# Hand-over from the on-chip adjacency build to the chunked neighbour sums that share its PSUM banks

A Trainium2 kernel in raw Bass, reviewed for correctness before it was run.

## The reference

~~~python
import numpy as np
import jax
import jax.numpy as jnp
def _softmax(x, axis=-1):
    return jax.nn.softmax(x, axis=axis)
def _gelu(x):
    return jax.nn.gelu(x, approximate=True)
def _silu(x):
    return jax.nn.silu(x)
def _sigmoid(x):
    return jax.nn.sigmoid(x)
def _layernorm(x, axis=-1, eps=1e-05):
    m = jnp.mean(x, axis=axis, keepdims=True)
    v = jnp.var(x, axis=axis, keepdims=True)
    return (x - m) / jnp.sqrt(v + eps)
def _scatter_add(tgt, idx, src, axis=0):
    return tgt.at[idx].add(src)
def _segment_sum(src, seg, n):
    return jax.ops.segment_sum(src, seg, n)
kernel_name = 'mk_gnn_preln_d4_gnn_r32_c1ab6c'
def setup_inputs(seed: int=0):
    np.random.seed(seed)
    _w = jnp.asarray
    def _rec_inputs():
        import jax
        import jax.numpy as jnp
        _gk = jax.random.key(seed)
        x = -0.0003713 + 1 * jax.random.normal(jax.random.fold_in(_gk, 1), (3125, 128), jnp.float32)
        _s = jax.random.randint(jax.random.fold_in(_gk, 2), (50000,), 0, 3125, jnp.int32)
        _d = jax.random.randint(jax.random.fold_in(_gk, 3), (50000,), 0, 3125, jnp.int32)
        _loop = jnp.arange(3125, dtype=jnp.int32)
        src = jnp.concatenate([_s, _d, _loop])
        dst = jnp.concatenate([_d, _s, _loop])
        _o = jnp.argsort(dst, stable=True)
        src = src[_o]
        dst = dst[_o]
        edge_type_8 = jax.random.randint(jax.random.fold_in(_gk, 13), (103125,), 0, 8, jnp.int32)
        return (x, src, dst, edge_type_8)
    x, src, dst, edge_type_8 = _rec_inputs()
    def _L0_gnn_setup():
        import jax, jax.numpy as jnp
        import numpy as np
        N_NODES = 3125
        N_EDGES = 50000
        D_IN = 128
        D_OUT = 128
        EPS = 1e-05
        key = jax.random.key(seed)
        ks = jax.random.split(key, 5)
        x = jax.random.normal(ks[0], (N_NODES, D_IN), dtype=jnp.float32)
        edge_index = jax.random.randint(ks[1], (2, N_EDGES), 0, N_NODES, dtype=jnp.int64)
        scale = 1.0 / np.sqrt(D_IN)
        W_root = jax.random.normal(ks[2], (D_IN, D_OUT), dtype=jnp.float32) * scale
        W_rel = jax.random.normal(ks[3], (D_IN, D_OUT), dtype=jnp.float32) * scale
        b_rel = jax.random.normal(ks[4], (D_OUT,), dtype=jnp.float32) * 0.01
        gamma = jnp.ones((D_OUT,), dtype=jnp.float32)
        beta = jnp.zeros((D_OUT,), dtype=jnp.float32)
        return {'x': x, 'edge_index': edge_index, 'W_root': W_root, 'W_rel': W_rel, 'b_rel': b_rel, 'gamma': gamma, 'beta': beta}
    _L0_gnn_all = _L0_gnn_setup()
    _L0_gnn_in = {k: v for k, v in _L0_gnn_all.items() if k in ('W_root', 'W_rel', 'b_rel', 'gamma', 'beta')}
    del _L0_gnn_all
    def _L1_gnn_setup():
        import jax, jax.numpy as jnp
        import numpy as np
        N_NODES = 50000
        N_EDGES = 25000
        D_IN = 128
        D_HID = 128
        key = jax.random.key(seed)
        ks = jax.random.split(key, 9)
        s_in = 1.0 / np.sqrt(D_IN)
        s_hid = 1.0 / np.sqrt(D_HID)
        return {'x': jax.random.normal(ks[0], (N_NODES, D_IN), dtype=jnp.float32), 'W_self0': jax.random.normal(ks[1], (D_HID, D_IN), dtype=jnp.float32) * s_in, 'W_neigh0': jax.random.normal(ks[2], (D_HID, D_IN), dtype=jnp.float32) * s_in, 'b0': jnp.zeros((D_HID,), dtype=jnp.float32), 'W_self1': jax.random.normal(ks[3], (D_HID, D_HID), dtype=jnp.float32) * s_hid, 'W_neigh1': jax.random.normal(ks[4], (D_HID, D_HID), dtype=jnp.float32) * s_hid, 'b1': jnp.zeros((D_HID,), dtype=jnp.float32), 'edge_src': jax.random.randint(ks[5], (N_EDGES,), 0, N_NODES, dtype=jnp.int32), 'edge_dst': jax.random.randint(ks[6], (N_EDGES,), 0, N_NODES, dtype=jnp.int32)}
    _L1_gnn_all = _L1_gnn_setup()
    _L1_gnn_in = {k: v for k, v in _L1_gnn_all.items() if k in ('W_self0', 'W_neigh0', 'b0', 'W_self1', 'W_neigh1', 'b1')}
    del _L1_gnn_all
    def _L2_gnn_setup():
        import jax, jax.numpy as jnp
        import numpy as np
        N, E, DIM, HEADS = (1250, 20000, 128, 8)
        HD = DIM // HEADS
        NEG_SLOPE = 0.2
        key = jax.random.key(seed)
        ks = jax.random.split(key, 10)
        s = 1.0 / np.sqrt(DIM)
        return {'x': jax.random.normal(ks[0], (N, DIM), dtype=jnp.float32), 'edge_index': jax.random.randint(ks[1], (2, E), 0, N, dtype=jnp.int64), 'W_src': jax.random.normal(ks[2], (DIM, DIM), dtype=jnp.float32) * s, 'b_src': jnp.zeros((DIM,), dtype=jnp.float32), 'W_dst': jax.random.normal(ks[3], (DIM, DIM), dtype=jnp.float32) * s, 'b_dst': jnp.zeros((DIM,), dtype=jnp.float32), 'att': jax.random.normal(ks[4], (HEADS, HD), dtype=jnp.float32) * (1.0 / np.sqrt(HD)), 'bias_out': jnp.zeros((DIM,), dtype=jnp.float32), 'ln_gamma': jnp.ones((DIM,), dtype=jnp.float32), 'ln_beta': jnp.zeros((DIM,), dtype=jnp.float32)}
    _L2_gnn_all = _L2_gnn_setup()
    _L2_gnn_in = {k: v for k, v in _L2_gnn_all.items() if k in ('W_src', 'b_src', 'W_dst', 'b_dst', 'att', 'bias_out', 'ln_gamma', 'ln_beta')}
    del _L2_gnn_all
    def _L3_gnn_setup():
        import jax, jax.numpy as jnp
        import numpy as np
        N_ENT = 3125
        def _rgcn_layer(x, W, SW, b, src, dst, rel):
            xt = jnp.einsum('nd,rde->rne', x, W)
            msg = xt[rel, src]
            agg = jax.ops.segment_sum(msg, dst, num_segments=x.shape[0])
            return jax.nn.relu(agg + x @ SW + b)
        key = jax.random.key(seed)
        ks = jax.random.split(key, 8)
        d, R, E = (128, 8, 18750)
        scale = 1.0 / np.sqrt(d)
        return {'entity_emb': jax.random.normal(ks[0], (N_ENT, d), dtype=jnp.float32), 'w1': jax.random.normal(ks[1], (R, d, d), dtype=jnp.float32) * scale, 'sl1': jax.random.normal(ks[2], (d, d), dtype=jnp.float32) * scale, 'b1': jnp.zeros((d,), dtype=jnp.float32), 'w2': jax.random.normal(ks[3], (R, d, d), dtype=jnp.float32) * scale, 'sl2': jax.random.normal(ks[4], (d, d), dtype=jnp.float32) * scale, 'b2': jnp.zeros((d,), dtype=jnp.float32), 'edge_index': jax.random.randint(ks[5], (2, E), 0, N_ENT, dtype=jnp.int64), 'edge_type': jax.random.randint(ks[6], (E,), 0, R, dtype=jnp.int64)}
    _L3_gnn_all = _L3_gnn_setup()
    _L3_gnn_in = {k: v for k, v in _L3_gnn_all.items() if k in ('w1', 'sl1', 'b1', 'w2', 'sl2', 'b2')}
    del _L3_gnn_all
    return {'x': x, 'src': src, 'dst': dst, 'edge_type_8': edge_type_8, 'L0_gnn_W_root': _L0_gnn_in['W_root'], 'L0_gnn_W_rel': _L0_gnn_in['W_rel'], 'L0_gnn_b_rel': _L0_gnn_in['b_rel'], 'L0_gnn_gamma': _L0_gnn_in['gamma'], 'L0_gnn_beta': _L0_gnn_in['beta'], 'L1_gnn_W_self0': _L1_gnn_in['W_self0'], 'L1_gnn_W_neigh0': _L1_gnn_in['W_neigh0'], 'L1_gnn_b0': _L1_gnn_in['b0'], 'L1_gnn_W_self1': _L1_gnn_in['W_self1'], 'L1_gnn_W_neigh1': _L1_gnn_in['W_neigh1'], 'L1_gnn_b1': _L1_gnn_in['b1'], 'L2_gnn_W_src': _L2_gnn_in['W_src'], 'L2_gnn_b_src': _L2_gnn_in['b_src'], 'L2_gnn_W_dst': _L2_gnn_in['W_dst'], 'L2_gnn_b_dst': _L2_gnn_in['b_dst'], 'L2_gnn_att': _L2_gnn_in['att'], 'L2_gnn_bias_out': _L2_gnn_in['bias_out'], 'L2_gnn_ln_gamma': _L2_gnn_in['ln_gamma'], 'L2_gnn_ln_beta': _L2_gnn_in['ln_beta'], 'L3_gnn_w1': _L3_gnn_in['w1'], 'L3_gnn_sl1': _L3_gnn_in['sl1'], 'L3_gnn_b1': _L3_gnn_in['b1'], 'L3_gnn_w2': _L3_gnn_in['w2'], 'L3_gnn_sl2': _L3_gnn_in['sl2'], 'L3_gnn_b2': _L3_gnn_in['b2']}
def reference(x, src, dst, edge_type_8, L0_gnn_W_root, L0_gnn_W_rel, L0_gnn_b_rel, L0_gnn_gamma, L0_gnn_beta, L1_gnn_W_self0, L1_gnn_W_neigh0, L1_gnn_b0, L1_gnn_W_self1, L1_gnn_W_neigh1, L1_gnn_b1, L2_gnn_W_src, L2_gnn_b_src, L2_gnn_W_dst, L2_gnn_b_dst, L2_gnn_att, L2_gnn_bias_out, L2_gnn_ln_gamma, L2_gnn_ln_beta, L3_gnn_w1, L3_gnn_sl1, L3_gnn_b1, L3_gnn_w2, L3_gnn_sl2, L3_gnn_b2):
    import jax
    import jax.numpy as jnp
    def _L0_gnn_ref(x, edge_index, W_root, W_rel, b_rel, gamma, beta):
        import jax, jax.numpy as jnp
        import numpy as np
        N_NODES = 3125
        N_EDGES = 50000
        D_IN = 128
        D_OUT = 128
        EPS = 1e-05
        src = edge_index[0]
        dst = edge_index[1]
        aggr = jax.ops.segment_sum(x[src], dst, num_segments=x.shape[0])
        h = aggr @ W_rel + b_rel + x @ W_root
        mean = jnp.mean(h, axis=0)
        var = jnp.mean(jnp.square(h - mean), axis=0)
        h_norm = (h - mean) * jax.lax.rsqrt(var + EPS) * gamma + beta
        return jax.nn.relu(h_norm)
    def _L1_gnn_ref(x, W_self0, W_neigh0, b0, W_self1, W_neigh1, b1, edge_src, edge_dst):
        import jax, jax.numpy as jnp
        import numpy as np
        N_NODES = 50000
        N_EDGES = 25000
        D_IN = 128
        D_HID = 128
        N = x.shape[0]
        deg = jax.ops.segment_sum(jnp.ones(edge_dst.shape, dtype=x.dtype), edge_dst, num_segments=N)
        inv_deg = (1.0 / jnp.maximum(deg, 1.0))[:, None]
        def sage_conv(h, W_self, W_neigh, b):
            agg = jax.ops.segment_sum(h[edge_src], edge_dst, num_segments=N) * inv_deg
            return h @ W_self.T + agg @ W_neigh.T + b
        h = jax.nn.relu(sage_conv(x, W_self0, W_neigh0, b0))
        h = sage_conv(h, W_self1, W_neigh1, b1)
        return h
    def _L2_gnn_ref(x, edge_index, W_src, b_src, W_dst, b_dst, att, bias_out, ln_gamma, ln_beta):
        import jax, jax.numpy as jnp
        import numpy as np
        N, E, DIM, HEADS = (1250, 20000, 128, 8)
        HD = DIM // HEADS
        NEG_SLOPE = 0.2
        n = x.shape[0]
        loops = jnp.arange(n, dtype=edge_index.dtype)
        src = jnp.concatenate([edge_index[0], loops])
        dst = jnp.concatenate([edge_index[1], loops])
        xs = (x @ W_src + b_src).reshape(n, HEADS, HD)
        xd = (x @ W_dst + b_dst).reshape(n, HEADS, HD)
        e = xs[src] + xd[dst]
        e = jnp.where(e >= 0, e, NEG_SLOPE * e)
        logits = jnp.einsum('ehc,hc->eh', e, att)
        m = jax.ops.segment_max(logits, dst, num_segments=n)
        ex = jnp.exp(logits - m[dst])
        denom = jax.ops.segment_sum(ex, dst, num_segments=n)
        alpha = ex / denom[dst]
        msg = xs[src] * alpha[:, :, None]
        out = jax.ops.segment_sum(msg, dst, num_segments=n)
        out = out.reshape(n, DIM) + bias_out
        h = out + x
        mu = jnp.mean(h, axis=-1, keepdims=True)
        var = jnp.var(h, axis=-1, keepdims=True)
        h = (h - mu) / jnp.sqrt(var + 1e-05) * ln_gamma + ln_beta
        return jax.nn.gelu(h, approximate=False)
    def _L3_gnn_ref(entity_emb, w1, sl1, b1, w2, sl2, b2, edge_index, edge_type):
        import jax, jax.numpy as jnp
        import numpy as np
        N_ENT = 3125
        def _rgcn_layer(x, W, SW, b, src, dst, rel):
            xt = jnp.einsum('nd,rde->rne', x, W)
            msg = xt[rel, src]
            agg = jax.ops.segment_sum(msg, dst, num_segments=x.shape[0])
            return jax.nn.relu(agg + x @ SW + b)
        src, dst = (edge_index[0], edge_index[1])
        x = _rgcn_layer(entity_emb, w1, sl1, b1, src, dst, edge_type)
        x = _rgcn_layer(x, w2, sl2, b2, src, dst, edge_type)
        return x
    edge_index = jnp.stack([src, dst])
    h = jnp.maximum(_layernorm(x, axis=-1), 0.0)
    x = x + _L0_gnn_ref(h, edge_index, L0_gnn_W_root, L0_gnn_W_rel, L0_gnn_b_rel, L0_gnn_gamma, L0_gnn_beta)
    h = jnp.maximum(_layernorm(x, axis=-1), 0.0)
    x = x + _L1_gnn_ref(h, L1_gnn_W_self0, L1_gnn_W_neigh0, L1_gnn_b0, L1_gnn_W_self1, L1_gnn_W_neigh1, L1_gnn_b1, src, dst)
    h = jnp.maximum(_layernorm(x, axis=-1), 0.0)
    x = x + _L2_gnn_ref(h, edge_index, L2_gnn_W_src, L2_gnn_b_src, L2_gnn_W_dst, L2_gnn_b_dst, L2_gnn_att, L2_gnn_bias_out, L2_gnn_ln_gamma, L2_gnn_ln_beta)
    h = jnp.maximum(_layernorm(x, axis=-1), 0.0)
    x = x + _L3_gnn_ref(h, L3_gnn_w1, L3_gnn_sl1, L3_gnn_b1, L3_gnn_w2, L3_gnn_sl2, L3_gnn_b2, edge_index, edge_type_8)
    return x
_drawn_inputs = setup_inputs
def setup_inputs(seed=0):
    import zlib
    import numpy as np
    out = dict(_drawn_inputs(seed))
    spreads = {'L0_gnn_gamma': (1.0, 0.2),
     'L0_gnn_beta': (0.0, 0.1),
     'L1_gnn_b0': (0.0, 0.1),
     'L1_gnn_b1': (0.0, 0.1),
     'L2_gnn_b_src': (0.0, 0.1),
     'L2_gnn_b_dst': (0.0, 2.0),
     'L2_gnn_bias_out': (0.0, 0.1),
     'L2_gnn_ln_gamma': (1.0, 0.2),
     'L2_gnn_ln_beta': (0.0, 0.1),
     'L3_gnn_b1': (0.0, 0.449),
     'L3_gnn_b2': (0.0, 2.0)}
    factors = {'L0_gnn_b_rel': 64.0, 'L2_gnn_W_dst': 26.407}
    for name, (base, spread) in spreads.items():
        noise = np.random.default_rng([zlib.crc32(name.encode()), seed]).standard_normal(out[name].shape)
        drawn = base * np.exp(spread * noise) if base else spread * noise
        out[name] = jnp.asarray(drawn.astype(out[name].dtype))
    for name, factor in factors.items():
        out[name] = (out[name] * factor).astype(out[name].dtype)
    return out
~~~

## The kernel before

This version failed with a data race:

~~~text
PsumBankConflict: PSUM bank conflict (core 0): Activation READ(sums) and the earlier PE WRITE(sums) both use PSUM bank 4, partitions 0-31, and nothing orders them: the earlier instruction is PE instruction #2499 and engine Activation is only synchronized with PE instructions through #2495. Two engines may not access one 2048-byte PSUM bank within the same 32-partition quadrant at the same time, reads included and whether or not their bytes overlap (here partitions 0-127 on PE and 0-127 on Activation): the bank is one single-ported RAM per partition and the hardware does not arbitrate. On trn2 the NEFF runs to completion and NRT reports TRAINIUM_NC_ERROR_TYPE_PSUM_COLLISION (NRT_EXEC_COMPLETED_WITH_ERR, code 1004), a colliding read can return corrupted data and a colliding Activation or DVE write is mostly dropped; measured for every pairing of a PE write, an Activation read or write and a DVE read or write in one block, clean across quadrants and across banks. Order the two with a semaphore wait, or put them on different banks. (neuron-cc's scheduler fences such pairs, in a pass concourse does not run; Tile serializes the accesses to each PSUM bank.)
Prior Instruction I-16140 :  PE Matmult out=[dt.float32@sums_set+2432:[[4096, 128], [1, 128]]] in=[dt.float32@ident_set:[[128, 128], [1, 128]], dt.float32@H_set+384:[[3200, 128], [1, 128]]] start_tensor_calc=True stop_tensor_calc=True is_transpose=True tile_size=(128, 128) tile_position=(0, 0)  update:S[s_pe]++1
[cut]
~~~

Parts that the change does not touch are left out, as marked.

~~~python
from contextlib import ExitStack
import concourse.bass as bass
from concourse import mybir
F32 = mybir.dt.float32
I32 = mybir.dt.int32
F16 = mybir.dt.float16
B16 = mybir.dt.bfloat16
ALU = mybir.AluOpType
ACT = mybir.ActivationFunctionType
AX = mybir.AxisListType
ENG = mybir.EngineType
P = 128
N = 3125
E = 103125
NT = -(-N // P)
NP = NT * P
LAST = N - (NT - 1) * P
ET = -(-E // P)
U = 13
IT = ET // U
BATCHES = ((0, 3), (3, 7), (7, 10), (10, U))
SPAN = ((0, 7), (7, U))
W = 4096 + P
R = 8
HEADS = 8
HD = P // HEADS
NCH = 8
CH = NP // NCH
EPS = 1e-5
BIG = 1e30
LEAD = 4
STRIDE = 512 - P
BANKS = 8
LASTFIRST = NP - P
HI = NT
WD = 4
CELLS = HI * WD
KT = 7
STEPS_OF = 19
SLOTS = STEPS_OF + 1
EPOCHS = 84
STEPS = EPOCHS * STEPS_OF
QUARTER = STEPS // 4
GROUP = 4
WINDOWS = EPOCHS // GROUP
SPANNED = GROUP * STEPS_OF + 1
CHUNK = 112
CHUNKS = 7
DST = CHUNK * WD
BLOCKS = CHUNK * CHUNKS
assert EPOCHS % GROUP == 0 and STEPS % 4 == 0 and STEPS >= ET + BLOCKS - 1 and KT * P >= BLOCKS
assert BLOCKS * WD >= N and SLOTS % 4 == 0 and SLOTS // 4 * CELLS <= 512
assert ET % U == 0 and ET * P >= E and CH * 4 <= 2048
# ... lines 54 to 81 left out
def build(nc, a, out):
    with ExitStack() as ctx:
        def sem(name):
            return ctx.enter_context(nc.semaphore(name))
        def sb(name, shape, dt=F32):
            return ctx.enter_context(nc.sbuf_tensor(name, shape, dt))
        V = Lane(nc.vector, sem("s_dve"))
        A = Lane(nc.scalar, sem("s_act"))
        T = Lane(nc.tensor, sem("s_pe"))
        G = Lane(nc.gpsimd, sem("s_pool"))
# ... lines 92 to 104 left out
        START = 16
# ... lines 106 to 110 left out
        X = sb("X", [P, NT, P])
        H = sb("H", [P, NT, P])
        HT = sb("HT", [P, NP])
# ... lines 114 to 140 left out
        sums = ctx.enter_context(nc.psum_tensor("sums", [P, BANKS * 512], F32))
        pb = [sums[:, i * 512:(i + 1) * 512] for i in range(BANKS)]
        bank = sums[:, :].rearrange("p (j c) -> p j c", c=512)
        def dram(name, shape):
            return nc.dram_tensor(name, shape, F32, kind="Internal").ap()
# ... lines 146 to 162 left out
        def tmp(stack, name, shape, dt=F32):
            return stack.enter_context(nc.sbuf_tensor(name, shape, dt))
        los = tmp(dense, "edge_lo", [P, EPOCHS, STEPS_OF], F16)
        cells = tmp(dense, "edge_cell", [P, EPOCHS, STEPS_OF], F16)
        iota_lo = tmp(dense, "iota_lo", [P, P, STEPS_OF], F16)
        iota_cell = tmp(dense, "iota_cell", [P, CELLS], F16)
        steprow = tmp(dense, "steprow", [1, EPOCHS, 32], I32)
        epochrow = tmp(dense, "epochrow", [1, WINDOWS, 16], I32)
        windowrow = tmp(dense, "windowrow", [1, WINDOWS], I32)
# ... lines 172 to 191 left out
        inside = below[:, 0:2 * STEPS].bitcast(F32)
        b0 = tmp(early, "epoch_block", [1, EPOCHS])
        nc.sync.wait_ge(*d0z)
        s_tabin = Dma(sem("s_tabin"))
# ... lines 196 to 297 left out
        V.did(V.after().tensor_copy(b0[:, :], bs0[:, :, 0]))
        V.did(V.after().tensor_tensor(jr, bs0, b0[:, :].unsqueeze(2).to_broadcast([1, EPOCHS, STEPS_OF]), ALU.subtract))
        V.did(V.after().tensor_scalar(step, jr, float(SLOTS // 4), None, ALU.is_ge))
        for q in (2, 3):
# ... lines 302 to 376 left out
                m = V.did(nc.vector.tensor_tensor(dst[:, tiles[0]:tiles[-1] + 1, :],
                                                  ps.rearrange("p (t d) -> p t d", d=w), rb, ALU.add))
                return then(tiles, m) if then else m
            return evac
        def plus_own(ps, tiles, m):
            V.after(m)
            m = V.did(nc.vector.tensor_tensor(tiles_of(H, tiles), ps, tiles_of(B1, tiles), ALU.add))
            A.did(A.after(m).activation(tiles_of(H, tiles), tiles_of(H, tiles), ACT.Relu))
            return m
        def bc(col):
            return col.unsqueeze(2).to_broadcast([P, NT, P])
        def normalise(src, dst):
            V.did(V.after().tensor_reduce(st["sum"][:, :], src[:, :, :], AX.X, ALU.add))
            V.did(V.after().tensor_scalar(st["mean"][:, :], st["sum"][:, :], 1.0 / P, None, ALU.mult))
            m = V.did(V.after().tensor_tensor(dst[:, :, :], src[:, :, :], bc(st["mean"][:, :]), ALU.subtract))
            m = A.did(A.after(m).activation(B1[:, :, :], dst[:, :, :], ACT.Square))
            V.did(V.after(m).tensor_reduce(st["var"][:, :], B1[:, :, :], AX.X, ALU.add))
            m = V.did(V.after().tensor_scalar(st["var"][:, :], st["var"][:, :], 1.0 / P, EPS, ALU.mult, ALU.add))
            m = A.did(A.after(m).activation(st["sd"][:, :], st["var"][:, :], ACT.Sqrt))
            return V.did(V.after(m).reciprocal(st["rstd"][:, :], st["sd"][:, :]))
        def pre_norm():
            normalise(X, H)
            return V.did(V.after().scalar_tensor_tensor(out=H[:, :, :], in0=H[:, :, :], scalar=0.0,
                                                        in1=bc(st["rstd"][:, :]), op0=ALU.max, op1=ALU.mult))
        s_tab = Dma(sem("s_tab"))
        def batch_of(k):
            return next(b for b, (lo, hi) in enumerate(BATCHES) if lo <= k < hi)
        def one_hot(k, col):
            return nc.vector.tensor_scalar(hot[:, k, :], iota[:, :], rel[:, bass.ds(col, 1)], None, ALU.is_equal)
        def first_hots():
            for k in range(LEAD):
                one_hot(k, k).then_inc(hot_n, 1)
        def first_nodes(eng, tile):
            row = d0row[0:1, tile // U, 0:U]
            return nc.values_load_multi_w_load_instructions(row, engines=(eng,), min_val=0, max_val=N)[1]
        def add_window(k, i, first, base, mmbase, n):
            nc.vector.wait_ge(mm_n, mmbase + i * U + (k + 1))
            nc.vector.wait_ge(add_n, base + i * U + k)
            av = acc[:, 0:n, bass.ds(first, P)]
            pv = pb[k % 4][:, 0:n * P].rearrange("p (a w) -> p a w", a=n)
            nc.vector.tensor_tensor(av, av, pv, ALU.add).then_inc(add_n, 1)
        def bank_free(k, i, base):
            nc.tensor.wait_ge(add_n, base + i * U + (k - 3 if k else 0))
        def slot(t):
            return (rows if t % (2 * U) < U else win)[:, t % U, :]
        def slot_sem(t):
            return (s_row if t % (2 * U) < U else s_odd)[t % U]
        def round_hots(i):
            return (hot, pbc)[i % 2]
        def zeros_into_banks(start, stop):
            for j in range(BANKS):
                w = 1 if stop else 512
                m = nc.tensor.matmul(pb[j][:, 0:w], zeros[:, 0:P], zeros[:, 0:w], start=start, stop=stop)
            return T.did(m)
        def clear_banks():
            T.need(A.now(), V.now())
            return zeros_into_banks(start=True, stop=False)
        def sum_in_banks(table, index, ready):
            hots0, summed0 = cnt[hots_n], cnt[summed_n]
            got0 = {s: cnt[s] for s in (*s_row, *s_odd)}
            def gather_rows_of_tiles():
                nc.gpsimd.wait_ge(*tabled)
                nc.gpsimd.wait_ge(*ready)
                nc.gpsimd.wait_ge(mm_n, cnt[mm_n])
                for t in range(ET):
                    nc.gpsimd.wait_ge(summed_n, summed0 + max(0, t - 2 * U + 1))
                    nc.gpsimd.indirect_dma_start(
                        slot(t), None, table[:, :],
                        bass.IndirectOffsetOnAxis(ap=index[:, t:t + 1], axis=0)).then_inc(slot_sem(t), 16)
            def compare_rounds():
                nc.vector.wait_ge(mm_n, cnt[mm_n])
                nc.vector.wait_ge(summed_n, summed0)
                for i in range(IT):
                    if i > 1:
                        nc.vector.wait_ge(summed_n, summed0 + (i - 1) * U)
                    for k in range(U):
                        t = i * U + k
                        made = nc.vector.tensor_scalar(round_hots(i)[:, k, :], iota[:, :], rel[:, t:t + 1], None,
                                                       ALU.is_equal)
                    made.then_inc(hots_n, 1)
            def places(i):
                return nc.values_load_multi_w_load_instructions(
                    offrow[0:1, i, 0:U], engines=(ENG.PE,), min_val=0, max_val=BANKS * 512 - P,
                    skip_runtime_bounds_check_because="clamped on the chip")[1]
            def add_tiles():
                nc.tensor.wait_ge(*placed)
                place = places(0)
                for i in range(IT):
                    nc.tensor.wait_ge(hots_n, hots0 + i + 1)
                    for k in range(U):
                        t = i * U + k
                        nc.tensor.wait_ge(slot_sem(t), got0[slot_sem(t)] + 16 * (t // (2 * U) + 1))
                        nc.tensor.matmul(sums[:, bass.ds(place[k], P)], slot(t), round_hots(i)[:, k, :],
                                         start=False, stop=False).then_inc(summed_n, 1)
                    if i < IT - 1:
                        place = places(i + 1)
            gather_rows_of_tiles()
            compare_rounds()
            add_tiles()
            closed = zeros_into_banks(start=False, stop=True)
            cnt[hots_n] += IT
            cnt[summed_n] += ET
            for s in (*s_row, *s_odd):
                cnt[s] += 16 * (IT // 2)
            return closed
        def own_into_banks(w):
            clear_banks()
            for j in range(BANKS):
                lo = j * STRIDE
                n = STRIDE if j < BANKS - 1 else 512
                nc.tensor.matmul(pb[j][:, 0:n], Wt[w][:, :], HT[:, lo:lo + n], start=False, stop=False)
        def relu_of_banks(dst, bias, done):
            b = bcol[bias][:, 0:1]
            head = dst[:, STRIDE:BANKS * STRIDE].rearrange("p (j c) -> p j c", c=STRIDE)[:, :, 0:P]
            A.did(A.after(done).activation(head, bank[:, 0:BANKS - 1, STRIDE:512], ACT.Identity, bias=b))
            A.did(nc.scalar.activation(dst[:, 0:P], pb[0][:, 0:P], ACT.Relu, bias=b))
            mid = dst[:, 0:(BANKS - 1) * STRIDE].rearrange("p (j c) -> p j c", c=STRIDE)[:, :, P:STRIDE]
            A.did(nc.scalar.activation(mid, bank[:, 0:BANKS - 1, P:STRIDE], ACT.Relu, bias=b))
            t = A.did(nc.scalar.activation(dst[:, (BANKS - 1) * STRIDE + P:NP], pb[BANKS - 1][:, P:512], ACT.Relu, bias=b))
            m = V.did(V.after(t).tensor_tensor(head, head, bank[:, 1:BANKS, 0:P], ALU.add))
            return A.did(A.after(m).activation(head, head, ACT.Relu))
        early.close()
        V.need(s_x.now())
        h = pre_norm()
        build = ExitStack()
        filled = [tmp(build, f"adj_window{j}", [P, SPANNED * CELLS]) for j in (0, 1)]
        hot_lo = [tmp(build, f"hot_lo{j}", [P, P, STEPS_OF], F16) for j in (0, 1)]
        hot_cell = [tmp(build, f"hot_cell{j}", [P, STEPS_OF, CELLS], F16) for j in (0, 1)]
        G.need(V.now(), T.now(), A.now())
        wiped = [G.did(nc.gpsimd.memset(filled[j][:, :], 0.0)) for j in (0, 1)]
        ehot_n, estep_n, ebuilt_n, eout_n = sem("s_epoch_hots"), sem("s_epoch_steps"), sem("s_epoch_built"), sem("s_epoch_out")
        s_adj = sem("s_adj_stored")
        def compare_epochs():
            V.after()
            for e in range(EPOCHS):
                if e > 1:
                    nc.vector.wait_ge(estep_n, e - 1)
                nc.vector.tensor_tensor(hot_lo[e % 2][:, :, :], iota_lo[:, :, :],
                                        los[:, e, :].unsqueeze(1).to_broadcast([P, P, STEPS_OF]), ALU.is_equal)
                nc.vector.tensor_tensor(hot_cell[e % 2][:, :, :],
                                        iota_cell[:, :].unsqueeze(1).to_broadcast([P, STEPS_OF, CELLS]),
                                        cells[:, e, :].unsqueeze(2).to_broadcast([P, STEPS_OF, CELLS]),
                                        ALU.is_equal).then_inc(ehot_n, 1)
        def count_edges():
            T.need(stepped, A.now())
            for e in range(EPOCHS):
                half = sums[:, (e % 2) * 2048:(e % 2 + 1) * 2048]
                place = nc.values_load_multi_w_load_instructions(
                    steprow[0:1, e, 0:SLOTS], engines=(ENG.PE,), min_val=0, max_val=(SPANNED - 1) * CELLS,
                    skip_runtime_bounds_check_because="made on the chip from counts")[1]
                place = [nc.s_assert_within(v, 0, 2048 - CELLS, skip_runtime_bounds_check_because="made on the chip")
                         for v in place[:STEPS_OF]] + [place[STEPS_OF]]
                if e > 1:
                    nc.tensor.wait_ge(eout_n, e - 1)
                for j in range(4):
                    nc.tensor.matmul(half[:, j * 512:j * 512 + SLOTS // 4 * CELLS], zeros[:, 0:P],
                                     zeros[:, 0:SLOTS // 4 * CELLS], start=True, stop=False)
                nc.tensor.wait_ge(ehot_n, e + 1)
                for k in range(STEPS_OF):
                    m = nc.tensor.matmul(half[:, bass.ds(place[k], CELLS)], hot_lo[e % 2][:, :, k], hot_cell[e % 2][:, k, :],
                                         start=False, stop=False)
                m.then_inc(estep_n, 1)
                if e:
                    nc.tensor.wait_ge(eout_n, e)
                    nc.tensor.matmul(half[:, 0:CELLS], ident[:, :],
                                     filled[(e - 1) // GROUP % 2][:, bass.ds(place[STEPS_OF], CELLS)],
                                     start=False, stop=False)
                for j in range(4):
                    m = nc.tensor.matmul(half[:, j * 512:j * 512 + 1], zeros[:, 0:P], zeros[:, 0:1], start=False, stop=True)
                m.then_inc(ebuilt_n, 1)
        def move_out():
            A.need(stepped)
            for w in range(WINDOWS):
                at = nc.values_load_multi_w_load_instructions(
                    epochrow[0:1, w, 0:GROUP], engines=(ENG.Activation,), min_val=0,
                    max_val=(SPANNED - SLOTS) * CELLS, skip_runtime_bounds_check_because="made on the chip from counts")[1]
                if w < 2:
                    nc.scalar.wait_ge(*wiped[w])
                else:
                    nc.scalar.wait_ge(s_adj, 16 * (w - 1))
                for g in range(GROUP):
                    e = w * GROUP + g
                    nc.scalar.wait_ge(ebuilt_n, e + 1)
                    if e:
                        nc.scalar.wait_ge(eout_n, e)
                    nc.scalar.activation(
                        filled[w % 2][:, bass.ds(at[g], SLOTS * CELLS)].rearrange("p (a c) -> p a c", a=4),
                        bank[:, (e % 2) * 4:(e % 2) * 4 + 4, 0:SLOTS // 4 * CELLS], ACT.Copy).then_inc(eout_n, 1)
        def store_windows():
            nc.sync.wait_ge(*stepped)
            for w in range(WINDOWS):
                first = nc.sync.value_load(windowrow[0:1, w:w + 1], min_val=0, max_val=KT * P * CELLS)
                nc.sync.wait_ge(eout_n, GROUP * (w + 1))
                if w:
                    nc.sync.wait_ge(s_adj, 16 * w)
                nc.sync.dma_start(adj[:, bass.ds(first, SPANNED * CELLS)], filled[w % 2][:, :]).then_inc(s_adj, 16)
        compare_epochs()
        count_edges()
        move_out()
        store_windows()
        T.need((ebuilt_n, EPOCHS))
        A.need((eout_n, EPOCHS))
        V.need((estep_n, EPOCHS), (eout_n, EPOCHS))
        build.close()
        dense.close()
        dense = ExitStack()
        held = [tmp(dense, f"adj_chunk{j}", [P, CHUNK, HI, WD]) for j in (0, 1)]
        AT = tmp(dense, "sumsT", [P, NP])
        dsum = tmp(dense, "degree_parts", [P, CHUNK, WD])
        s_held = [Dma(sem("s_chunk0")), Dma(sem("s_chunk1"))]
        nc.sync.wait_ge(s_adj, 16 * WINDOWS)
        nc.sync.wait_ge(eout_n, EPOCHS)
        nc.sync.wait_ge(ehot_n, EPOCHS)
        nc.sync.wait_ge(ebuilt_n, EPOCHS)
        def load_chunk(c, b, *marks):
            for mark in marks:
                nc.sync.wait_ge(*mark)
            s_held[b].did(nc.sync.dma_start(held[b][:, :, :, :].rearrange("p b h w -> p (b h w)"),
                                            adj[:, c * CHUNK * CELLS:(c + 1) * CHUNK * CELLS]))
        def aggregate(order, first, tables, drained, evict, beside=None):
            for n, c in enumerate(order):
                b = (first + n) % 2
                T.need(s_held[b].now(), drained[n % 2])
                ps = pb[n % 2][:, 0:DST]
                for hi in range(HI):
                    m = nc.tensor.matmul(ps.rearrange("p (b w) -> p b w", w=WD), tables[:, hi, :], held[b][:, :, hi, :],
                                         start=(hi == 0), stop=(hi == HI - 1))
                m = T.did(m)
                extra = beside(c, b) if beside else m
                if n + 2 < len(order):
                    load_chunk(order[n + 2], b, m, extra)
                drained[n % 2] = evict(c, ps, m)
            return drained
        def dst_of(t, c):
            return t[:, c * DST:(c + 1) * DST]
        def keep(c, ps, m):
            A.need(m)
            return A.did(nc.scalar.activation(dst_of(AT, c), ps, ACT.Copy))
        def keep_mean(c, ps, m):
            V.need(m)
            return V.did(nc.vector.tensor_tensor(dst_of(AT, c), ps, dst_of(invdeg, c), ALU.mult))
        def degrees(c, b):
            V.after(s_held[b].now())
            m = V.did(nc.vector.tensor_reduce(dsum[:, :, :], held[b][:, :, :, :].rearrange("p b h w -> p b w h"), AX.X, ALU.add))
            T.need(m, V.now())
            t = T.did(nc.tensor.matmul(pb[2][:, 0:DST], ones[:, :], dsum[:, :, :].rearrange("p b w -> p (b w)"),
                                       start=True, stop=True))
            V.did(V.after(t).tensor_scalar(dst_of(invdeg, c), pb[2][:, 0:DST], 1.0, None, ALU.max))
            V.did(V.after().reciprocal(dst_of(invdeg, c), dst_of(invdeg, c)))
            return m
        load_chunk(0, 0)
        load_chunk(1, 1)
        turn(lambda t: H[:, t, :], to(HT, cols_of), h)
        V.did(V.after().memset(AT[:, BLOCKS * WD:NP], 0.0))
        A.need(V.now())
        drained = aggregate(range(CHUNKS), 0, H, [A.now(), A.now()], keep, degrees)
        load_chunk(0, 1, T.now(), V.now())
        summed = A.now()
        nc.vector.wait_ge(*s_in.now())
        V.did(V.after().scalar_tensor_tensor(out=relidx[:, 0:ET], in0=relidx[:, 0:ET], scalar=float(NP),
                                             in1=srcs[:, 0:ET], op0=ALU.mult, op1=ALU.add))
        V.did(V.after().tensor_scalar(d0[:, 0:ET], d0[:, 0:ET], float(LASTFIRST), None, ALU.min))
        V.did(V.after().tensor_tensor(rel[:, 0:ET], rel[:, 0:ET].bitcast(I32), d0[:, 0:ET], ALU.subtract))
        tabled = V.did(V.after().tensor_copy(d0row[0:1, :, 0:U], d0[0:1, 0:ET + U].rearrange("p (i k) -> p i k", k=U)))
        place, firsts = offrow[0:1, :, 0:U], d0row[0:1, :, 0:U]
        V.did(V.after().tensor_scalar(place, firsts, float(STRIDE), None, ALU.is_ge))
        for j in range(2, BANKS):
            V.did(V.after().scalar_tensor_tensor(out=place, in0=firsts, scalar=float(j * STRIDE),
                                                 in1=place, op0=ALU.is_ge, op1=ALU.add))
        placed = V.did(V.after().scalar_tensor_tensor(out=place, in0=place, scalar=float(P),
                                                      in1=firsts, op0=ALU.mult, op1=ALU.add))
        for c in range(NCH):
            b = 4 + c % 4
            T.need(last_evac[b], A.now(), summed)
            s = slice(c * CH, (c + 1) * CH)
            nc.tensor.matmul(pb[b][:, 0:CH], Wt["L0_rel"][:, :], AT[:, s], start=True, stop=False)
            m = T.did(nc.tensor.matmul(pb[b][:, 0:CH], Wt["L0_root"][:, :], HT[:, s], start=False, stop=True))
            A.need(m)
            last_evac[b] = A.did(nc.scalar.activation(B1T[:, s], pb[b][:, 0:CH], ACT.Identity,
                                                      bias=bcol["L0_b_rel"][:, 0:1]))
        uT = B1T[:, 0:N]
        V.did(V.after(A.now()).tensor_reduce(bn["sum"][:, :], uT, AX.X, ALU.add))
        V.did(V.after().tensor_scalar(bn["mean"][:, :], bn["sum"][:, :], 1.0 / N, None, ALU.mult))
        m = V.did(V.after().tensor_scalar(B1T[:, :], B1T[:, :], bn["mean"][:, 0:1], None, ALU.subtract))
        m = A.did(A.after(m, T.now()).activation(HT[:, 0:N], uT, ACT.Square))
        V.did(V.after(m).tensor_reduce(bn["ss"][:, :], HT[:, 0:N], AX.X, ALU.add))
        m = V.did(V.after().tensor_scalar(bn["var"][:, :], bn["ss"][:, :], 1.0 / N, EPS, ALU.mult, ALU.add))
        m = A.did(A.after(m).activation(bn["sd"][:, :], bn["var"][:, :], ACT.Sqrt))
        V.did(V.after(m).reciprocal(bn["rstd"][:, :], bn["sd"][:, :]))
        m = V.did(V.after().tensor_tensor(bn["scale"][:, :], bn["rstd"][:, :], bcol["L0_gamma"][:, :], ALU.mult))
        m = A.did(A.after(m).activation(HT[:, :], B1T[:, :], ACT.Relu, bias=bcol["L0_beta"][:, 0:1],
                                        scale=bn["scale"][:, 0:1]))
        turn(lambda t: HT[:, t * P:(t + 1) * P], add_to_x, m)
        h = pre_norm()
        A.need(T.now())
        turn(lambda t: H[:, t, :], to(HT, cols_of), h)
        T.need(h)
        drained = aggregate((6, 0, 1, 2, 3, 4, 5), 0, H, [A.now(), A.now()], keep_mean)
        mean = V.now()
        load_chunk(0, 0, T.now())
        def relu_rows(tiles, m):
            A.did(A.after(m).activation(tiles_of(H, tiles), tiles_of(H, tiles), ACT.Relu))
            return m
        product([(AT, Wt["L1_n0"][:, :]), (HT, Wt["L1_s0"][:, :])], plus_row(H, bfull["L1_b0"], relu_rows), mean)
        A.need(T.now())
        turn(lambda t: H[:, t, :], to(HT, cols_of), A.now())
        V.did(V.after(T.now()).tensor_tensor(X[:, :, :], X[:, :, :],
                                             bfull["L1_b1"][:, :].unsqueeze(1).to_broadcast([P, NT, P]), ALU.add))
        T.need(A.now())
        drained = aggregate((5, 0, 1, 2, 3, 4, 6), 0, H, [A.now(), A.now()], keep_mean)
        mean = V.now()
        product([(AT, Wt["L1_n1"][:, :]), (HT, Wt["L1_s1"][:, :])], add_to_x, mean)
        h = pre_norm()
        A.need(T.now())
        turn(lambda t: H[:, t, :], to(HT, cols_of), h)
        V.need(T.now())
        dense.close()
        acc = sb("acc", [P, 2, W])
        buffers = sb("edge_buffers", [P, 4, U, P])
        rows = buffers[:, 0]
        hot = buffers[:, 1]
        win = buffers[:, 2]
        pbc = buffers[:, 3]
        hotT = pbc
        stage = [b[:, 0:R, :] for b in (rows, hot, win, pbc)]
        rl = sb("rl", [P, 3, P])
        lk = sb("lk", [P, 3, P])
        lgs = sb("lgs", [P, U * HEADS])
        prob = sb("prob", [P, U, HEADS])
        lg = sb("lg", [P, ET, HEADS])
        fst = sb("fst", [P, ET])
        lst = sb("lst", [P, ET])
        dstr = {n: sb("dstr_" + n, [P, ET], I32) for n in ("own", "prev", "next")}
        car = sb("car", [P, 2 * HEADS])
        cs = sb("cs", [HEADS, 4, P])
        AT = acc[:, 0, 0:NP]
        DG = acc[:, 1, 0:NP]
        both = acc[:, :, :].rearrange("p a w -> p (a w)")[:, 0:NT * 2 * P].rearrange("p (t d) -> p t d", d=2 * P)
        s_dstr = Dma(sem("s_dstr"))
        nc.sync.wait_ge(*T.now())
        nc.sync.wait_ge(*V.now())
        for n in ("own", "prev", "next"):
            s_dstr.did(nc.sync.dma_start(dstr[n][:, :], a["dst_" + n]))
        V.need(T.now())
        product([(HT, w_sd[:, :])], plus_row(both, b_sd), A.now(), per_bank=2)
        nc.sync.wait_ge(*V.now())
        s_tab.did(nc.sync.dma_start(xs_t.rearrange("(t p) d -> p t d", p=P), both[:, :, 0:P]))
        t2 = s_tab.did(nc.sync.dma_start(xd_t[0:NP, :].rearrange("(t p) d -> p t d", p=P), both[:, :, P:2 * P]))
        for q, s in enumerate((*s_save, s_lgout)):
            lo, hi = q * P // (len(s_save) + 1), (q + 1) * P // (len(s_save) + 1)
            nc.sync.dma_start(xd_t[NP + lo:NP + hi, :], ones[lo:hi, :]).then_inc(s, 16)
            cnt[s] += 16
            nc.sync.wait_ge(s, cnt[s])
        tab = s_tab.now()
        TS = [k % 2 for k in range(U - 1)] + [2]
        TB = [(0, 1, 5)[s] for s in TS]
        EB = [(2, 3, 6)[s] for s in TS]
        def load_window(k, tile):
            first = nc.sync.value_load(d0[0:1, bass.ds(tile, 1)], min_val=0, max_val=N)
            return nc.sync.dma_start(win[:, k, :], xd_t[bass.ds(first, P), :])
        nc.gpsimd.wait_ge(*tab)
        nc.sync.wait_ge(*tab)
        nc.tensor.wait_ge(*A.now())
        with nc.allow_non_contiguous_dma(reason="window rows"):
            for k in range(U):
                load_window(k, k).then_inc(s_win[k], 16)
                cnt[s_win[k]] += 16
        V.after()
        first_hots()
        V.did(V.after(s_dstr.now()).tensor_tensor(fst[:, :], dstr["own"][:, :], dstr["prev"][:, :], ALU.not_equal))
        V.did(V.after().tensor_tensor(lst[:, :], dstr["own"][:, :], dstr["next"][:, :], ALU.not_equal))
        V.did(V.after(T.now()).tensor_tensor(H[:, :, :], H[:, :, :],
                                             bfull["L2_bias_out"][:, :].unsqueeze(1).to_broadcast([P, NT, P]), ALU.add))
        base = dict(cnt)
        A.after()
        def turn_hot(k):
            nc.tensor.transpose(pb[TB[k]][:, 0:P], hot[:, k, :], ident[:, :]).then_inc(tr_n, 1)
        def copy_hot(k):
            nc.scalar.activation(hotT[:, k, :], pb[TB[k]][:, 0:P], ACT.Copy).then_inc(trc_n, 1)
        for k in (0, 1):
            nc.tensor.wait_ge(hot_n, base[hot_n] + k + 1)
            turn_hot(k)
        nc.scalar.wait_ge(tr_n, base[tr_n] + 1)
        copy_hot(0)
        for t in range(ET):
            k = t % U
            b = batch_of(k)
            if t >= U and k == BATCHES[b][0]:
                nc.gpsimd.wait_ge(s_save[b], cnt[s_save[b]] + (t // U) * 16)
            nc.gpsimd.indirect_dma_start(
                rows[:, k, :], None, xs_t[:, :],
                bass.IndirectOffsetOnAxis(ap=srcs[:, t:t + 1], axis=0)).then_inc(s_row[k], 16)
        for i in range(IT):
            n0 = i * U
            first = first_nodes(ENG.SP, n0 + U)
            for lo, hi in BATCHES:
                nc.sync.wait_ge(mm_n, base[mm_n] + n0 + hi)
                for k in range(lo, hi):
                    nc.sync.dma_start(win[:, k, :], xd_t[bass.ds(first[k], P), :]).then_inc(s_win[k], 16)
            nc.sync.wait_ge(lgc_n, base[lgc_n] + i + 1)
            nc.sync.dma_start(lg_e.rearrange("(t p) h -> p t h", p=P)[:, bass.ds(n0, U), :],
# ... lines 778 to 1035 left out
def kernel(**inputs):
# ... lines 1037 to 1060 left out
    aps = {n: nc.dram_tensor("in_" + n, v.shape, mybir.dt.from_np(v.dtype), kind="ExternalInput").ap()
           for n, v in arrays.items()}
    out = nc.dram_tensor("out", (N, P), F32, kind="ExternalOutput").ap()
# ... lines 1064 to 1067 left out
~~~

## The change

The kernel counts edges into an adjacency table on TensorE, epoch by epoch, in two halves of PSUM. ScalarE moves each half to SBUF and windows of it are stored to DRAM. The table then returns in seven chunks through two buffers and is multiplied with the node features for the first two GNN layers. The edit makes TensorE wait for ScalarE's last move out of PSUM before it uses the banks for transposes and sums.

~~~diff
--- before.py
+++ after.py
@@ -573,9 +573,9 @@
         compare_epochs()
         count_edges()
         move_out()
         store_windows()
-        T.need((ebuilt_n, EPOCHS))
+        T.need((ebuilt_n, EPOCHS), (eout_n, EPOCHS))
         A.need((eout_n, EPOCHS))
         V.need((estep_n, EPOCHS), (eout_n, EPOCHS))
         build.close()
         dense.close()
~~~

## The check

The check is the build for the chip, then a run in the instruction-level simulator with its race detector on. The run must end, and the outputs must be finite and agree with the reference within bounds. The ways it can end:

A. it passes
B. a data race: two accesses to the same memory (SBUF, PSUM or DRAM) that nothing orders, a PSUM bank conflict among them
C. a semaphore race: a wait that different increments can meet, or an increment or clear that is not ordered with a wait and can change what the wait sees
D. deadlock or hang: instructions wait on each other for ever, whether the build finds the cycle, the simulator stops, or the run times out
E. NaN or inf turns up in an output or on the way
F. wrong values: finite, but they differ from the reference by more than the check allows
G. a read of memory that was never written or still holds another tile's data, or an access out of bounds
H. the build refuses the kernel: no space, an operand or instruction that the hardware rules do not allow, or a check of the builder such as low-precision accumulation
I. the chip stops the program with an error

## The review, before the run

**The reported conflict.** Epoch 83 is odd, so `move_out` reads `bank[:, 4:8]` for it. The conflicting PE write is a transpose with input `H_set+384` and output `sums_set+2432`, which is bank 4, columns 384–511. It belongs to the first `turn` after the build.

Before the edit PE waited only for `ebuilt_n` at 84, its own increment. Now `T.need((ebuilt_n, EPOCHS), (eout_n, EPOCHS))` also waits for ScalarE's 84th copy. `eout_n` gets one increment per copy, and 21 windows × 4 give 84. This orders all eight banks against the move-out, which is what the bank × quadrant rule in the Trainium skill's page "PSUM — Partial Sum Buffer" asks for.

**Deadlock.** ScalarE's last copy needs `ebuilt_n >= 84` and `eout_n >= 83`. PE posts the former before its new wait, so there is no cycle.

**Build loop.**
- A half is cleared at epoch e after `eout_n >= e-1`, so the copy of epoch e-2 is done.
- `filled[w % 2]` is rewritten after `s_adj >= 16*(w-1)`, so store w-2 has landed.
- Stores are serial through `s_adj >= 16*w`.
- The carry matmul waits for `eout_n >= e`.

**Reused SBUF.**
- `held` is loaded after SP waits for `s_adj`, `eout_n`, `ehot_n` and `ebuilt_n` in full.
- VectorE's memset of `AT` follows `estep_n` and `eout_n` at 84.

**Aggregate, banks and semaphores.**
- Banks 0 and 1 are written after `drained[n % 2]`. Before the third pass, VectorE's reads of them reach PE through `product(..., mean)`.
- Bank 2 in `degrees` waits for `V.now()`.
- Each reload of `held[b]` waits for the PE mark, and in the first pass also for VectorE's reduce.
- Each `s_held[b]` load is consumed before the next is issued, so its counts are unambiguous.
- A chunk uses 448 fp32 columns, 1792 bytes, inside one bank.

**Which chunk is in which buffer.** This is the place that deserves the least trust. `aggregate` uses `b = (first + n) % 2` and reloads that buffer with `order[n + 2]`.

- Pass 1, `range(7)`: n=5 uses chunk 5 in buffer 1 and n=6 uses chunk 6 in buffer 0. It ends with held[0]=6 and held[1]=5. `load_chunk(0, 1, ...)` then makes held[1]=0.
- Pass 2, `(6, 0, 1, 2, 3, 4, 5)`, first=0: it expects 6 in buffer 0 and 0 in buffer 1, which is right. Its n=5 is chunk 4 in buffer 1 and its n=6 is chunk 5 in buffer 0. It ends with held[0]=5 and held[1]=4.
- Then comes `load_chunk(0, 0, T.now())`. The arguments are chunk 0 and buffer 0, so chunk 5 is overwritten and held[1] still holds chunk 4.
- Pass 3, `(5, 0, 1, 2, 3, 4, 6)`, first=0: n=0 wants chunk 5 in buffer 0 and finds chunk 0. n=1 wants chunk 0 in buffer 1 and finds chunk 4. From n=2 on the reloads are right.

The loads are well ordered and the memory is written, so no race or uninitialised read is raised. The code simply sums the wrong destinations. `keep_mean` writes chunk 0's sums to AT columns 2240–2687 and chunk 4's to columns 0–447, each scaled by the other nodes' `invdeg`.

That makes 896 of 3125 nodes wrong in the second convolution of layer 1. Neighbour means over about 33 edges resemble each other, so the error in x there is roughly 0.15 per element. Layers 2 and 3 spread it to other nodes. A few percent in the output is a fair estimate, far above fp32 rounding. The needed call would have loaded buffer 1.

**Other risk.** The earlier run stopped before most of this code, so a further race in the parts left out is possible. A loose bound could also hide the error.

Chances: A 6%, B 11%, C 1%, D 2%, E 1%, F 76%, G 1%, H 1%, I 1%.

Forecast: F.

## The result

The version gave wrong values.

~~~text
output 0 (3125, 128): relative error 2.422e-02 (under 2e-2 is asked for); farthest at (657, 36): 68.64482116699219 for 62.58198928833008
~~~

## The repair

A later version passed the same check. Against the failing version:

~~~diff
--- before.py
+++ after.py
@@ -667,19 +667,19 @@
         m = A.did(A.after(m).activation(HT[:, :], B1T[:, :], ACT.Relu, bias=bcol["L0_beta"][:, 0:1],
                                         scale=bn["scale"][:, 0:1]))
         turn(lambda t: HT[:, t * P:(t + 1) * P], add_to_x, m)
         h = pre_norm()
         A.need(T.now())
         turn(lambda t: H[:, t, :], to(HT, cols_of), h)
         T.need(h)
         drained = aggregate((6, 0, 1, 2, 3, 4, 5), 0, H, [A.now(), A.now()], keep_mean)
         mean = V.now()
-        load_chunk(0, 0, T.now())
+        load_chunk(0, 1, T.now())
         def relu_rows(tiles, m):
             A.did(A.after(m).activation(tiles_of(H, tiles), tiles_of(H, tiles), ACT.Relu))
             return m
         product([(AT, Wt["L1_n0"][:, :]), (HT, Wt["L1_s0"][:, :])], plus_row(H, bfull["L1_b0"], relu_rows), mean)
         A.need(T.now())
         turn(lambda t: H[:, t, :], to(HT, cols_of), A.now())
         V.did(V.after(T.now()).tensor_tensor(X[:, :, :], X[:, :, :],
                                              bfull["L1_b1"][:, :].unsqueeze(1).to_broadcast([P, NT, P]), ALU.add))
         T.need(A.now())
~~~

## Why

**The fault.** The code assumes one placement of the adjacency chunks in `held` and loads another. `aggregate` picks its buffer by position, `b = (first + n) % 2`. It refills that buffer with `order[n + 2]`, so, with `first` 0, the loads before a pass must put the first two entries of `order` into buffers 0 and 1. No instruction carries the chunk number `c` along with the buffer. In the two passes that evict with `keep_mean`, the `c` of the loop only decides where `keep_mean` writes and which part of `invdeg` scales the result.

**The trace, with `first` 0 in every pass.**
- Pass 1, `range(CHUNKS)`, ends with chunk 6 in buffer 0 and chunk 5 in buffer 1. `load_chunk(0, 1, T.now(), V.now())` puts chunk 0 in buffer 1.
- Pass 2, `(6, 0, 1, 2, 3, 4, 5)`, finds 6 and 0 where it wants them. Position 5 uses chunk 4 in buffer 1 and position 6 uses chunk 5 in buffer 0.
- `load_chunk(0, 0, T.now())` then writes chunk 0 over chunk 5 in buffer 0. Buffer 1 still holds chunk 4.
- Pass 3, `(5, 0, 1, 2, 3, 4, 6)`, takes buffer 0 for chunk 5 and gets chunk 0. It takes buffer 1 for chunk 0 and gets chunk 4. Its refills make every later position right.

With `DST` = 112 × 4 = 448, chunk 0's sums land in `AT` columns 2240–2687 and chunk 4's in columns 0–447, each scaled by another chunk's `invdeg`. That is 896 columns of wrong neighbour means. `product` with `L1_n1` and `add_to_x` carries them into X.

**Why only the final comparison sees it.** The load waits for `T.now()`, PE waits for `s_held[b].now()`, and both buffers hold fully written data. Order, bounds and finiteness are all intact, so the run ends with a relative error of 2.422e-02 where under 2e-2 is asked for. Two of seven chunks in one convolution are wrong, which fits an error that exceeds the bound only slightly.

**The repair.** The single changed line, `load_chunk(0, 1, T.now())`, leaves chunk 5 in buffer 0 from pass 2 and puts chunk 0 in buffer 1. Both entries that pass 3 needs are then in place. The mark `T.now()` still covers PE's last read of buffer 1, at position 5 of pass 2. The line cures the cause: the bound is unchanged and the data is now right. The later version passed.

**What has nothing to do with it.** The edit under review, `T.need((ebuilt_n, EPOCHS), (eout_n, EPOCHS))`, is untouched by the repair. It orders the first transposes after ScalarE's last copy out of bank 4, and the run no longer stops at that conflict. The wrong load already stood in the earlier version, which stopped at the conflict before any output was compared.

**Not settled.** The farthest element is at node 657. If AT columns follow node order, that lies in chunk 1, outside the two wrong ranges. Layers 2 and 3 do mix nodes along edges, so a maximum elsewhere is possible, but no intermediate tensor is shown. The error after layer 1 alone was not run.

## On a chip

Yes, as far as the printed code shows, the chip would form the same wrong sums and this fault would raise no error, since the load, the waits and the matmuls are all well ordered and merely carry the wrong chunk. This rests on the code; no chip run is shown.

## The review in hindsight

The review named the cause and the letter. What decided it was writing down the contents of `held[0]` and `held[1]` at the end of each pass, then comparing them with the first two entries of the next `order`. That gave "It ends with held[0]=5 and held[1]=4" and, after `load_chunk(0, 0, T.now())`, the mismatch with `(5, 0, 1, 2, 3, 4, 6)`. Its remedy, loading buffer 1, is the line that the repair changes.

It also treated the edited wait as sound on counts (21 × 4 = 84 increments of `eout_n`) and kept looking in code the edit did not touch, where the fault lay.

Its "roughly 0.15 per element" after layer 1 is an estimate that no run shows. Its "few percent in the output" agrees with the reported 2.422e-02. The margin over the bound was narrow, so the caution that a loose bound could hide the error was warranted.

## What to carry to other kernels

When data is left in double buffers from one pass to the next, write down which block each buffer holds at the end of the pass, and compare it with what the next pass expects at its first positions. Waits and a race detector deal with order, not with whether the right block was loaded: here every wait was met and only the comparison with the reference failed. After a race is repaired, read the code behind the point where the run stopped, because nothing there had been checked by its values.
